# DLRM top tower: embedding lookups, pairwise dot products and a three-layer MLP

A Trainium2 kernel in raw Bass, and a series of changes to it. Each change is traced through the code, then its result is given.

The kernel works through 2048 samples in eight blocks of 256. Embedding features reach `XT` through the two `psA` banks, either from indirect DMA rows that the tensor engine transposes or from one-hot products with tables split into high and low parts. `phase_b` forms Gram matrices of four samples at a time in `psG`, and `phase_c`, one block behind, transposes their columns into `pairs` and runs the three layers through the two `psC` banks in 16 units per block. The vector and scalar engines empty the banks, the sync and gpsimd queues load data. Explicit semaphores such as `a_full`, `a_done`, `c_full` and `c_done` order every hand-over; block 7's `phase_c` runs alone in a tail.

## The inputs

The reference program's inputs, by name, type and shape:

~~~text
r_bottom_output: float32 [2048, 128]
ids: int32 [2048, 26]
tbl_0: float32 [12500, 128]
tbl_1: float32 [1250, 128]
tbl_2: float32 [12500, 128]
tbl_3: float32 [1250, 128]
tbl_4: float32 [125000, 128]
tbl_5: float32 [12500, 128]
tbl_6: float32 [1000, 128]
tbl_7: float32 [1000, 128]
tbl_8: float32 [1000, 128]
tbl_9: float32 [1000, 128]
tbl_10: float32 [1000, 128]
tbl_11: float32 [12500, 128]
tbl_12: float32 [1000, 128]
tbl_13: float32 [12500, 128]
tbl_14: float32 [12500, 128]
tbl_15: float32 [12500, 128]
tbl_16: float32 [1000, 128]
tbl_17: float32 [1250, 128]
tbl_18: float32 [1250, 128]
tbl_19: float32 [1250, 128]
tbl_20: float32 [12500, 128]
tbl_21: float32 [1000, 128]
tbl_22: float32 [1000, 128]
tbl_23: float32 [1250, 128]
tbl_24: float32 [1250, 128]
tbl_25: float32 [1000, 128]
W_top1: float32 [479, 512]
b_top1: float32 [512]
W_top2: float32 [512, 256]
b_top2: float32 [256]
W_top3: float32 [256, 1]
~~~

## The kernel

This version passes the check below.

~~~python
import concourse.bass as bass
from concourse import mybir
from contextlib import ExitStack
TABLES = 26
F = TABLES + 1
D = 128
BATCH = 2048
N1, N2 = 512, 256
S, J = 4, 64
BLOCK = S * J
BLOCKS = BATCH // BLOCK
HALVES = BLOCK // 128
GM = S * F
GW = F - 1
ONEHOT = [6, 7, 8, 9, 10, 12]
RAW = 3
VP, VK = 125, 8
BUFFER = [0, 1, 2, 3, 0, 1, 2, 3, 2]
ROWS = [(0, 1), (2, 3), (4, 5), (11, 13), (14, 15), (17, 18), (16, 21), (19, 20), (22, 23), (24, 25)]
NO, NR = len(ONEHOT), len(ROWS)
EXTRA = 6
SHARED = 8
SHARED_TABLE = NO + 2
BY_ONEHOT = ONEHOT + list(ROWS[EXTRA]) + [ROWS[SHARED][0]]
GROUPS = [(g, 3) for g in range(1, 25, 3)] + [(25, 2)]
def group_columns():
    at, out = 0, []
    for g, n in GROUPS:
        out.append(at)
        at += n * (g + n - 1)
    return out, at
GROUP_AT, ZUSED = group_columns()
ZC = 3
ZW = ZC * 128
A_UNITS = [[("onehot", n) for n in range(NO // 2)],
           [("rows", p) for p in range(7)] + [("bottom", 0)] + [("rows", p) for p in range(7, NR)]]
NA = [len(units) for units in A_UNITS]
C_UNITS = [("columns", q) for q in range(9)] + [("chunk", c) for c in range(ZC)] + \
          [("layer1", 0), ("layer1", 1), ("layer2", 0), ("layer3", 0)]
NC = len(C_UNITS) // 2
NHI = ZC + 4
GSETS = 8
STEPS = [("rows", 0), ("onehot", 0), ("C", 0), ("C", 1), ("rows", 1), ("C", 2), ("C", 3), ("onehot", (1, 0, 4)),
         ("C", 4), ("C", 5), ("onehot", (1, 4, 8)), ("C", 6), ("C", 7), ("rows", 2), ("onehot", (2, 0, 4)), ("C", 8),
         ("rows", 3), ("onehot", (2, 4, 8)), ("C", 9), ("rows", 4), ("C", 10), ("onehot", 3), ("C", 11), ("rows", 5),
         ("C", 12), ("rows", 6), ("C", 13), ("bottom", 0), ("onehot", 4), ("C", 14), ("rows", 7), ("onehot", (5, 0, 4)),
         ("rows", 8), ("onehot", (5, 4, 8)), ("rows", 9), ("C", 15)] + [("B", k) for k in range(GSETS)]
FIRST_STEPS = [("onehot", 0), ("rows", 0), ("onehot", 1), ("rows", 1), ("onehot", 2), ("rows", 2), ("onehot", 3),
               ("rows", 3), ("onehot", 4), ("rows", 4), ("onehot", 5), ("rows", 5), ("rows", EXTRA), ("bottom", 0)] + \
              [("rows", p) for p in range(EXTRA + 1, NR)] + [("B", k) for k in range(GSETS)]
LAST_OF_UNIT = [(1, 4, 8), 3, (5, 4, 8)]
ALL = range(VK)
MAKE = {("C", 0): [(2, 0, range(0, 4))], ("C", 1): [(2, 0, [4, 5])], ("C", 3): [(2, 0, [6, 7])], ("C", 12): [(4, 0, ALL)], ("C", 13): [(5, 0, ALL)],
        ("bottom", 0): [(SHARED_TABLE, 0, ALL)], ("rows", 7): [(3, 1, ALL)], ("C", 15): [(0, 1, ALL)],
        **{("B", k): [(1, 1, [k])] for k in range(GSETS)}}
MADE_AHEAD = (3, 0, 1)
def dlrm_tower(nc, bottom, ids, ids_by_table, tables, w1, b1, w2, b2, w3, identity, vocab, out):
    fp32, fp32r, i32 = mybir.dt.float32, mybir.dt.float32r, mybir.dt.int32
    ALU = mybir.AluOpType
    ACT = mybir.ActivationFunctionType
    ctx = ExitStack()
    with ctx:
        def sb(name, shape, dt=fp32):
            return ctx.enter_context(nc.sbuf_tensor(name, shape, dt))
        def pb(name, shape):
            return ctx.enter_context(nc.psum_tensor(name, shape, fp32))
        def sem(name):
            return ctx.enter_context(nc.semaphore(name))
        idx = [sb(f"idx{i}", [128, HALVES, TABLES], i32) for i in range(2)]
        rows = sb("rows", [128, NR, 2, HALVES, D])
        bottom_rows = sb("bottom_rows", [128, HALVES, D])
        ids_bc = sb("ids_bc", [128, len(BY_ONEHOT), BLOCK], i32)
        onehot = sb("onehot", [128, max(BUFFER) + 1, VK, BLOCK], fp32r)
        table_hi = sb("table_hi", [128, NO, VK * D], fp32r)
        table_lo = sb("table_lo", [128, NO, VK * D], fp32r)
        vocab_sb = sb("vocab_sb", [128, VK])
        ident = sb("ident", [128, 128])
        XT = sb("XT", [128, J, S, F])
        bottom_hi = sb("bottom_hi", [128, BLOCK], fp32r)
        bottom_lo = sb("bottom_lo", [128, BLOCK], fp32r)
        gram = sb("gram", [GM, J, GW])
        pairs = sb("pairs", [J, S, ZW])
        pairs_hi = sb("pairs_hi", [128, ZC, BLOCK], fp32r)
        pairs_lo = sb("pairs_lo", [128, ZC, BLOCK], fp32r)
        h1_hi = sb("h1_hi", [128, N1 // 128, BLOCK], fp32r)
        h1_lo = sb("h1_lo", [128, N1 // 128, BLOCK], fp32r)
        h2 = sb("h2", [128, N2 // 128, BLOCK])
        h1 = h2
        y = sb("y", [1, 2, BLOCK])
        w1_hi = sb("w1_hi", [128, N1 // 128, N1], fp32r)
        w1_lo = sb("w1_lo", [128, N1 // 128, N1], fp32r)
        w2_hi = sb("w2_hi", [128, N1 // 128, N2], fp32r)
        w2_lo = sb("w2_lo", [128, N1 // 128, N2], fp32r)
        w3_sb = sb("w3_sb", [128, N2 // 128])
        b1_sb = sb("b1_sb", [128, N1 // 128])
        b2_sb = sb("b2_sb", [128, N2 // 128])
        with nc.sbuf_tensor("raw", [128, RAW, VK * D], fp32) as raw:
            pass
        shared = sb("shared", [128, 2, VK * D], fp32r)
        psA = [pb(f"psA{i}", [128, 512]) for i in range(2)]
        psG = [pb(f"psG{i}", [128, 2, 512]) for i in range(2)]
        psC = [pb(f"psC{i}", [128, 512]) for i in range(2)]
        idx_ready = [sem(f"idx_ready{i}") for i in range(2)]
        rows_ready = [sem(f"rows_ready{p}") for p in range(NR)]
        bottom_ready = sem("bottom_ready")
        bottom_split = sem("bottom_split")
        ids_ready = [sem(f"ids_ready{i}") for i in range(len(BY_ONEHOT))]
        onehot_made = [sem(f"onehot_made{t}") for t in range(len(BY_ONEHOT))]
        onehot_used = [sem(f"onehot_used{t}") for t in range(NO)]
        raw_ready = [sem(f"raw_ready{i}") for i in range(RAW)]
        hi_made = sem("hi_made")
        raw_split = sem("raw_split")
        consts_ready = sem("consts_ready")
        vocab_ready = sem("vocab_ready")
        weights_ready = sem("weights_ready")
        pads_set = sem("pads_set")
        a_full = [sem(f"a_full{i}") for i in range(2)]
        a_done = [sem(f"a_done{i}") for i in range(2)]
        g_full = sem("g_full")
        g_part = [sem(f"g_part_{e}") for e in ("vector", "scalar")]
        g_done = [sem(f"g_done{e}") for e in ("vector", "scalar")]
        c_full = [sem(f"c_full{i}") for i in range(2)]
        c_hi_made = sem("c_hi_made")
        h1_split = sem("h1_split")
        c_done = [sem(f"c_done{i}") for i in range(2)]
        out_done = [sem(f"out_done{i}") for i in range(2)]
        XT_by_feature = XT[:, :, :, :].rearrange("p j s f -> p f s j")
        def xt_views(kind, n):
            if kind == "bottom":
                return XT_by_feature[:, 0:1, :, :], psA[1][:, 0:BLOCK].rearrange("p (f s j) -> p f s j", s=S, j=J)
            a, b = ROWS[n] if kind == "rows" else ONEHOT[2 * n:2 * n + 2]
            src = psA[kind == "rows"][:, 0:2 * BLOCK].rearrange("p (f s j) -> p f s j", s=S, j=J)
            return XT_by_feature[:, a + 1:b + 2:b - a, :, :], src
        def a_count(bank, unit, m):
            return m * NA[bank] + (A_UNITS[bank].index(unit) + 1)
        def as_register(engine, count):
            return count if isinstance(count, int) else engine.to_reg(count)
        def table_parts(t):
            if t < NO:
                return table_hi[0:VP, t, :], table_lo[0:VP, t, :]
            if t == SHARED_TABLE:
                return [shared[0:VP, i, :] for i in (0, 1)]
            at = 2 * (t - NO)
            return [w[0:VP, at:at + 2, :].rearrange("p t n -> p (t n)") for w in (w1_hi, w1_lo)]
        def two_d(w):
            return w.rearrange("p t n -> p (t n)")
        w1_pieces = w1.rearrange("(i t p) n -> i p t n", i=2, p=128)
        PIECES = [(*table_parts(t), VP) for t in range(NO + 2)] + [(two_d(w2_hi[:, :, :]), two_d(w2_lo[:, :, :]), 128)] + \
                 [(two_d(w1_hi[:, i:i + 2, :]), two_d(w1_lo[:, i:i + 2, :]), 128) for i in (0, 2)] + \
                 [(*table_parts(SHARED_TABLE), VP)]
        assert (len(PIECES) - 1) % RAW == RAW - 1
        block = ctx.enter_context(nc.Block())
        @block.sync
        def _(sp):
            def load_idx(m, at, parity):
                sp.dma_start(idx[parity][:, :, :], ids[bass.ds(at, BLOCK), :].rearrange(
                    "(h p) f -> p h f", p=128)).then_inc(idx_ready[parity], 16)
            def load_bottom(at):
                sp.dma_start(bottom_rows[:, :, :], bottom[bass.ds(at, BLOCK), :].rearrange(
                    "(h p) d -> p h d", p=128)).then_inc(bottom_ready, 16)
            def load_ids(i, at):
                sp.dma_start(ids_bc[:, i, :], ids_by_table[BY_ONEHOT[i]:BY_ONEHOT[i] + 1, bass.ds(at, BLOCK)]
                             .partition_broadcast(128)).then_inc(ids_ready[i], 16)
            def load_piece(n):
                if n >= RAW:
                    sp.wait_ge(raw_split, n - RAW + 1)
                if n < NO + 2 or n == len(PIECES) - 1:
                    src = tables[BY_ONEHOT[min(n, SHARED_TABLE)]].rearrange("(p k) d -> p (k d)", k=VK)
                    sp.dma_start(raw[0:112, n % RAW, :], src[0:112, :]).then_inc(raw_ready[n % RAW], 16)
                    sp.dma_start(raw[112:VP, n % RAW, :], src[112:VP, :]).then_inc(raw_ready[n % RAW], 16)
                else:
                    src = w1_pieces[n - NO - 3] if n > NO + 2 else w2.rearrange("(t p) n -> p t n", p=128)
                    sp.dma_start(raw[:, n % RAW, :].rearrange("p (t n) -> p t n", t=src.shape[1]),
                                 src).then_inc(raw_ready[n % RAW], 32)
            load_idx(0, 0, 0)
            load_piece(0)
            sp.dma_start(vocab_sb[0:VP, :], vocab).then_inc(vocab_ready, 16)
            load_ids(0, 0)
            load_ids(1, 0)
            load_piece(1)
            sp.dma_start(ident[:, :], identity).then_inc(consts_ready, 16)
            load_piece(2)
            for i in range(2, NO + 2):
                load_ids(i, 0)
            load_idx(1, BLOCK, 1)
            load_bottom(0)
            for n in range(RAW, NO + 2):
                load_piece(n)
            for i in (2,) + MADE_AHEAD:
                sp.wait_ge(onehot_made[i], 1)
                load_ids(i, BLOCK)
            load_ids(SHARED_TABLE, BLOCK)
            for n in range(NO + 2, len(PIECES)):
                load_piece(n)
            sp.dma_start(w3_sb[:, :], w3).then_inc(weights_ready, 16)
            sp.dma_start(b1_sb[:, :], b1).then_inc(weights_ready, 16)
            sp.dma_start(b2_sb[:, :], b2).then_inc(weights_ready, 16)
            def store_y(m, parity):
                sp.wait_ge(c_done[1], (m + 1) * NC)
                sp.dma_start(out[bass.ds(m * BLOCK, BLOCK), :].rearrange("b o -> o b"),
                             y[:, parity, :]).then_inc(out_done[parity], 16)
            def refill(m, i, odd, running=True, more=2):
                for t in (2, 4, 5)[not running:]:
                    sp.wait_ge(onehot_made[t], m + 1)
                    load_ids(t, (m + 1) * BLOCK)
                sp.wait_ge(a_full[1], a_count(1, ("bottom", 0), m))
                load_bottom((m + 1) * BLOCK)
                if odd:
                    sp.wait_ge(onehot_made[SHARED_TABLE], i + 1)
                    load_ids(SHARED_TABLE, (m + 2) * BLOCK)
                if more >= 2:
                    for t in MADE_AHEAD:
                        sp.wait_ge(onehot_made[t], m + 2)
                        load_ids(t, (m + 2) * BLOCK)
                    sp.wait_ge(rows_ready[NR - 1], (m + 1) * 64)
                    load_idx(m + 2, (m + 2) * BLOCK, odd)
                if running:
                    store_y(m - 1, 1 - odd)
            refill(0, 0, 0, running=False)
            refill(1, 0, 1)
            with sp.Fori(1, BLOCKS // 2 - 1) as i:
                refill(i * 2, i, 0)
                refill(i * 2 + 1, i, 1)
            refill(BLOCKS - 2, BLOCKS // 2 - 1, 0, more=1)
            store_y(BLOCKS - 2, 0)
            store_y(BLOCKS - 1, 1)
            for parity in range(2):
                sp.wait_ge(out_done[parity], BLOCKS // 2 * 16)
        @block.gpsimd
        def _(pool):
            def gather_block(m, parity, visit, reuse=True):
                pool.wait_ge(idx_ready[parity], (visit + 1) * 16)
                for p, pair in enumerate(ROWS):
                    if p == EXTRA and not reuse:
                        continue
                    if reuse:
                        count = as_register(pool, a_count(1, ("rows", p), m - 1))
                        pool.wait_ge(idx_ready[parity], 16)
                        pool.wait_ge(a_full[1], count)
                    for n, t in enumerate(pair):
                        if (p, n) == (SHARED, 0) and parity == 1:
                            continue
                        for h in range(HALVES):
                            nc.gpsimd.indirect_dma_start(
                                rows[:, p, n, h, :], None, tables[t],
                                bass.IndirectOffsetOnAxis(ap=idx[parity][:, h, t:t + 1], axis=0),
                            ).then_inc(rows_ready[p], 16)
            gather_block(0, 0, 0, reuse=False)
            gather_block(1, 1, 0)
            with pool.Fori(1, BLOCKS // 2) as i:
                gather_block(i * 2, 0, i)
                gather_block(i * 2 + 1, 1, i)
        @block.tensor
        def _(pe):
            def onehot_products(features, t, slices):
                for k in slices:
                    for q, part in enumerate(table_parts(t)):
                        last = nc.tensor.matmul(features, part[:, k * D:(k + 1) * D], onehot[0:VP, BUFFER[t], k, :],
                                                start=(k == 0 and q == 0), stop=(k == VK - 1 and q == 1))
                return last
            def onehot_table(t, m, first, slices=ALL):
                if 0 in slices:
                    if t % 2 == 0 and not (first and t == 0):
                        pe.wait_ge(a_done[0], a_count(0, ("onehot", t // 2), m) - 1)
                    if first:
                        pe.wait_ge(raw_split, t + 1)
                    pe.wait_ge(onehot_made[t], m + 1)
                last = onehot_products(psA[0][:, t % 2 * BLOCK:(t % 2 + 1) * BLOCK], t, slices)
                if VK - 1 in slices:
                    last.then_inc(a_full[0] if t % 2 == 1 else onehot_used[t], 1)
            def bottom_output(m, first):
                pe.wait_ge(a_done[1], a_count(1, ("bottom", 0), m) - 1)
                if first:
                    pe.wait_ge(consts_ready, 16)
                pe.wait_ge(bottom_ready, (m + 1) * 16)
                for h in range(HALVES):
                    last = nc.tensor.transpose(psA[1][:, h * 128:(h + 1) * 128], bottom_rows[:, h, :], ident[:, :])
                last.then_inc(a_full[1], 1)
            def extra_tables(m):
                pe.wait_ge(a_done[1], a_count(1, ("rows", EXTRA), m) - 1)
                for i, t in enumerate((NO, NO + 1)):
                    pe.wait_ge(raw_split, t + 1)
                    pe.wait_ge(onehot_made[t], 1)
                    last = onehot_products(psA[1][:, i * BLOCK:(i + 1) * BLOCK], t, ALL)
                last.then_inc(a_full[1], 1)
            def gathered_rows(p, m, i, odd, first):
                if not (first and p == 0):
                    pe.wait_ge(a_done[1], a_count(1, ("rows", p), m) - 1)
                if first:
                    pe.wait_ge(consts_ready, 16)
                if p == SHARED and odd:
                    pe.wait_ge(raw_split, len(PIECES))
                    pe.wait_ge(onehot_made[SHARED_TABLE], i + 1)
                    onehot_products(psA[1][:, 0:BLOCK], SHARED_TABLE, ALL)
                if p == EXTRA:
                    pe.wait_ge(rows_ready[p], m * 64)
                elif p == SHARED:
                    pe.wait_ge(rows_ready[p], i * 96 + (96 if odd else 64))
                else:
                    pe.wait_ge(rows_ready[p], (m + 1) * 64)
                for n in range(1 if p == SHARED and odd else 0, 2):
                    for h in range(HALVES):
                        last = nc.tensor.transpose(psA[1][:, (n * HALVES + h) * 128:(n * HALVES + h + 1) * 128],
                                                   rows[:, p, n, h, :], ident[:, :])
                last.then_inc(a_full[1], 1)
            def phase_b(k, m, first):
                if k == 0:
                    for i in range(2):
                        pe.wait_ge(a_done[i], (m + 1) * NA[i])
                if not first or k >= 2:
                    for e in range(2):
                        pe.wait_ge(g_done[e], m * GSETS + k - 1)
                for i in range(8):
                    last = nc.tensor.matmul(psG[k % 2][0:GM, i // 4, (i % 4) * S * GW:(i % 4 + 1) * S * GW],
                                            XT[:, 8 * k + i, :, :].rearrange("p s f -> p (s f)"), XT[:, 8 * k + i, :, 1:F],
                                            start=True, stop=True)
                last.then_inc(g_full, 1)
            def layer(out_rows, w_hi, w_lo, n, features, chunks, ends):
                columns = slice(n * 128, (n + 1) * 128)
                products = [p for t in chunks for hi, lo in [features[t]]
                            for p in ((w_hi[:, t, columns], hi), (w_hi[:, t, columns], lo), (w_lo[:, t, columns], hi))]
                for q, (w, x) in enumerate(products):
                    last = nc.tensor.matmul(out_rows, w, x, start=(ends[0] and q == 0),
                                            stop=(ends[1] and q == len(products) - 1))
                return last
            def phase_c(u, m, first):
                kind, n = C_UNITS[u]
                bank = psC[u % 2]
                bank_free = as_register(pe, m * NC + u // 2)
                if kind == "columns":
                    grams_there = as_register(pe, (m + 1) * GSETS)
                    pe.wait_ge(consts_ready, 16)
                    if n == 0:
                        for i in range(2):
                            pe.wait_ge(g_done[i], grams_there)
                elif kind == "chunk":
                    columns_there = [as_register(pe, m * NC + 5 - i) for i in range(2)]
                    pe.wait_ge(pads_set, 1)
                    if n == 0:
                        for i in range(2):
                            pe.wait_ge(c_done[i], columns_there[i])
                if not first or u >= 2:
                    pe.wait_ge(c_done[u % 2], bank_free)
                if kind == "columns":
                    g0, count = GROUPS[n]
                    for i in range(count):
                        last = nc.tensor.transpose(bank[0:J, i * GM:(i + 1) * GM], gram[:, :, g0 - 1 + i],
                                                   ident[0:GM, 0:GM])
                elif kind == "chunk":
                    for s in range(S):
                        last = nc.tensor.transpose(bank[:, s * J:(s + 1) * J], pairs[:, s, n * 128:(n + 1) * 128],
                                                   ident[0:J, 0:J])
                elif kind == "layer1":
                    if n == 0:
                        pe.wait_ge(bottom_split, m + 1)
                        if first:
                            pe.wait_ge(raw_split, len(PIECES) - 1)
                            pe.wait_ge(weights_ready, 3 * 16)
                    features = [(pairs_hi[:, t, :], pairs_lo[:, t, :]) for t in range(ZC)] + \
                               [(bottom_hi[:, :], bottom_lo[:, :])]
                    chunk_order = (ZC, 0, 1, 2)
                    for i in range(2):
                        for t in chunk_order:
                            if n == 0 and i == 0 and t < ZC:
                                unit = C_UNITS.index(("chunk", t))
                                pe.wait_ge(c_done[unit % 2], m * NC + (unit // 2 + 1))
                            last = layer(bank[:, i * BLOCK:(i + 1) * BLOCK], w1_hi, w1_lo, 2 * n + i, features,
                                         [t], (t == chunk_order[0], t == chunk_order[-1]))
                elif kind == "layer2":
                    features = [(h1_hi[:, t, :], h1_lo[:, t, :]) for t in range(N1 // 128)]
                    for i in range(2):
                        for t in range(N1 // 128):
                            if i == 0 and t % 2 == 0:
                                pe.wait_ge(h1_split, m * 2 + (t // 2 + 1))
                            elif i == 0:
                                pe.wait_ge(c_done[t // 2], m * NC + 7)
                            last = layer(bank[:, i * BLOCK:(i + 1) * BLOCK], w2_hi, w2_lo, i, features,
                                         [t], (t == 0, t == N1 // 128 - 1))
                else:
                    pe.wait_ge(c_done[0], m * NC + 8)
                    for t in range(N2 // 128):
                        last = nc.tensor.matmul(bank[0:1, 0:BLOCK], w3_sb[:, t:t + 1], h2[:, t, :],
                                                start=(t == 0), stop=(t == N2 // 128 - 1))
                last.then_inc(c_full[u % 2], 1)
            def block_steps(m, i, odd, first=False, second=False):
                for step, n in FIRST_STEPS if first else STEPS:
                    if first and (step, n) == ("rows", EXTRA):
                        extra_tables(m)
                    elif step == "onehot":
                        if isinstance(n, tuple):
                            onehot_table(n[0], m, first, range(n[1], n[2]))
                        else:
                            onehot_table(n, m, first)
                    elif step == "rows":
                        gathered_rows(n, m, i, odd, first)
                    elif step == "bottom":
                        bottom_output(m, first)
                    elif step == "B":
                        phase_b(n, m, first)
                    elif not first:
                        phase_c(n, m - 1, second)
            block_steps(0, 0, 0, first=True)
            block_steps(1, 0, 1, second=True)
            with pe.Fori(1, BLOCKS // 2) as i:
                block_steps(i * 2, i, 0)
                block_steps(i * 2 + 1, i, 1)
            for u in range(len(C_UNITS)):
                phase_c(u, BLOCKS - 1, False)
        def gram_views(k, b, s):
            rows_to = F * (s + 1)
            src = psG[k % 2][0:rows_to, b, 0:4 * S * GW].rearrange("p (j s g) -> p j s g", s=S, g=GW)[:, :, s, :]
            return gram[0:rows_to, 8 * k + 4 * b:8 * k + 4 * b + 4, :], src
        def parts(k, s, m):
            return (m * GSETS + k) * (S - 1) + (S - s)
        def pair_views(n):
            g0, count = GROUPS[n]
            width = g0 + count - 1
            src = psC[n % 2][0:J, 0:count * GM].rearrange("p (g s f) -> p g s f", s=S, f=F)[:, :, :, 0:width]
            dst = pairs[:, :, GROUP_AT[n]:GROUP_AT[n] + count * width].rearrange("p s (g f) -> p g s f", g=count)
            return dst, src
        @block.vector
        def _(dve):
            nc.vector.memset(pairs[:, :, ZUSED:], 0.0).then_inc(pads_set, 1)
            def make_onehot(t, m, slices=ALL, first=False, visit=None):
                if 0 in slices:
                    dve.wait_ge(ids_ready[t], (m + 1 if visit is None else visit + 1) * 16)
                if 0 in slices and not (first and t < 4):
                    if t == SHARED_TABLE:
                        dve.wait_ge(onehot_used[2], m + 1)
                    elif t == 2 and not first:
                        dve.wait_ge(a_full[1], a_count(1, ("rows", SHARED), m - 1))
                    elif t == 3 and not first:
                        dve.wait_ge(a_full[0], a_count(0, ("onehot", 1), m - 1))
                    elif t >= 4:
                        if t % 2 == 1:
                            dve.wait_ge(a_full[0], a_count(0, ("onehot", (t - 4) // 2), m))
                        else:
                            dve.wait_ge(onehot_used[t - 4], m + 1)
                    elif t == 0:
                        dve.wait_ge(onehot_used[4], m)
                    else:
                        dve.wait_ge(a_full[0], a_count(0, ("onehot", 2), m - 1))
                for k in slices:
                    last = nc.vector.tensor_scalar(onehot[0:VP, BUFFER[t], k, :], ids_bc[0:VP, t, :],
                                                   vocab_sb[0:VP, k:k + 1], None, ALU.is_equal)
                if VK - 1 in slices:
                    last.then_inc(onehot_made[t], 1)
            def split_piece(n):
                hi, lo, lanes = PIECES[n]
                dve.wait_ge(hi_made, n + 1)
                nc.vector.tensor_tensor(lo, raw[0:lanes, n % RAW, :], hi.bitcast(fp32),
                                        ALU.subtract).then_inc(raw_split, 1)
            def phase_a(n, m):
                dve.wait_ge(a_full[0], a_count(0, ("onehot", n), m))
                dst, src = xt_views("onehot", n)
                nc.vector.tensor_copy(dst, src).then_inc(a_done[0], 1)
            def bottom_output(m):
                dve.wait_ge(a_done[1], a_count(1, ("bottom", 0), m))
                nc.vector.tensor_tensor(bottom_lo[:, :].rearrange("p (s j) -> p s j", s=S),
                                        XT[:, :, :, 0].rearrange("p j s -> p s j"),
                                        bottom_hi[:, :].bitcast(fp32).rearrange("p (s j) -> p s j", s=S),
                                        ALU.subtract).then_inc(bottom_split, 1)
            def phase_b(k, m):
                dve.wait_ge(g_full, m * GSETS + k + 1)
                for s in reversed(range(S)):
                    dst, src = gram_views(k, 0, s)
                    if s < S - 1:
                        dve.wait_ge(g_part[0], parts(k, s + 1, m))
                    nc.vector.tensor_copy(dst, src).then_inc(g_part[0] if s else g_done[0], 1)
            def phase_c(u, m):
                kind, n = C_UNITS[u]
                if kind == "chunk":
                    dve.wait_ge(c_hi_made, m * NHI + n + 1)
                    nc.vector.tensor_tensor(pairs_lo[:, n, :], psC[u % 2][:, 0:BLOCK],
                                            pairs_hi[:, n, :].bitcast(fp32), ALU.subtract).then_inc(c_done[u % 2], 1)
                elif kind == "layer1":
                    for i in range(2):
                        dve.wait_ge(c_hi_made, m * NHI + (ZC + 2 * n + i + 1))
                        nc.vector.tensor_tensor(h1_lo[:, 2 * n + i, :], h1[:, i, :], h1_hi[:, 2 * n + i, :].bitcast(fp32),
                                                ALU.subtract).then_inc(c_done[u % 2] if i else h1_split, 1)
                elif u % 2 == 0:
                    dve.wait_ge(c_full[0], m * NC + u // 2 + 1)
                    if kind == "columns":
                        dst, src = pair_views(n)
                        last = nc.vector.tensor_copy(dst, src)
                    else:
                        for i in range(2):
                            last = nc.vector.tensor_scalar(h2[:, i, :], psC[0][:, i * BLOCK:(i + 1) * BLOCK],
                                                           b2_sb[:, i:i + 1], 0.0, ALU.add, ALU.max)
                    last.then_inc(c_done[0], 1)
            def first_block():
                dve.wait_ge(vocab_ready, 16)
                for t in range(NO + 2):
                    split_piece(t)
                    make_onehot(t, 0, first=True)
                    if t in (2, 4):
                        phase_a((t - 2) // 2, 0)
                phase_a(2, 0)
                split_piece(NO + 2)
                dve.wait_ge(a_full[1], a_count(1, ("rows", EXTRA), 0))
                bottom_output(0)
                make_onehot(3, 1)
                split_piece(NO + 3)
                make_onehot(0, 1)
                split_piece(NO + 4)
                dve.wait_ge(raw_split, len(PIECES) - 1)
                split_piece(NO + 5)
                for k in range(GSETS):
                    make_onehot(1, 1, [k])
                    phase_b(k, 0)
            def block_steps(m, i, odd, second=False, final=False):
                if second:
                    dve.wait_ge(weights_ready, 3 * 16)
                for step, n in STEPS:
                    for t, ahead, slices in MAKE.get((step, n), []):
                        if t == SHARED_TABLE:
                            if odd:
                                make_onehot(t, m, visit=i)
                        elif not (final and ahead):
                            make_onehot(t, m + ahead, slices)
                    if step == "onehot" and n in LAST_OF_UNIT:
                        phase_a(LAST_OF_UNIT.index(n), m)
                    elif step == "bottom":
                        bottom_output(m)
                    elif step == "B":
                        phase_b(n, m)
                    elif step == "C":
                        phase_c(n, m - 1)
            first_block()
            block_steps(1, 0, 1, second=True)
            with dve.Fori(1, BLOCKS // 2 - 1) as i:
                block_steps(i * 2, i, 0)
                block_steps(i * 2 + 1, i, 1)
            block_steps(BLOCKS - 2, BLOCKS // 2 - 1, 0)
            block_steps(BLOCKS - 1, BLOCKS // 2 - 1, 1, final=True)
            for u in range(len(C_UNITS)):
                phase_c(u, BLOCKS - 1)
        @block.scalar
        def _(act):
            def split_piece(n):
                hi, lo, lanes = PIECES[n]
                act.wait_ge(raw_ready[n % RAW], (n // RAW + 1) * 32)
                nc.scalar.copy(hi, raw[0:lanes, n % RAW, :]).then_inc(hi_made, 1)
            def phase_a(kind, n, m):
                act.wait_ge(a_full[1], a_count(1, (kind, n), m))
                if kind == "bottom":
                    nc.scalar.copy(bottom_hi[:, :], psA[1][:, 0:BLOCK])
                dst, src = xt_views(kind, n)
                nc.scalar.copy(dst, src).then_inc(a_done[1], 1)
            def phase_b(k, m):
                act.wait_ge(g_full, m * GSETS + k + 1)
                for s in reversed(range(S)):
                    dst, src = gram_views(k, 1, s)
                    if s < S - 1:
                        act.wait_ge(g_part[1], parts(k, s + 1, m))
                    nc.scalar.copy(dst, src).then_inc(g_part[1] if s else g_done[1], 1)
            def phase_c(u, m, visit, parity):
                kind, n = C_UNITS[u]
                if kind == "chunk":
                    act.wait_ge(c_full[u % 2], m * NC + u // 2 + 1)
                    nc.scalar.copy(pairs_hi[:, n, :], psC[u % 2][:, 0:BLOCK]).then_inc(c_hi_made, 1)
                elif kind == "layer1":
                    act.wait_ge(c_full[u % 2], m * NC + u // 2 + 1)
                    if n == 1:
                        act.wait_ge(c_done[0], m * NC + 7)
                    for i in range(2):
                        for h in (h1[:, i, :], h1_hi[:, 2 * n + i, :]):
                            last = nc.scalar.activation(h, psC[u % 2][:, i * BLOCK:(i + 1) * BLOCK],
                                                        ACT.Relu, bias=b1_sb[:, 2 * n + i:2 * n + i + 1])
                        last.then_inc(c_hi_made, 1)
                elif u % 2 == 1:
                    act.wait_ge(c_full[1], m * NC + u // 2 + 1)
                    if kind == "columns":
                        dst, src = pair_views(n)
                        last = nc.scalar.copy(dst, src)
                    else:
                        if not (isinstance(visit, int) and visit == 0):
                            act.wait_ge(out_done[parity], visit * 16)
                        last = nc.scalar.copy(y[:, parity, :], psC[1][0:1, 0:BLOCK])
                    last.then_inc(c_done[1], 1)
            def block_steps(m, i, odd, first=False, second=False):
                if second:
                    act.wait_ge(weights_ready, 3 * 16)
                if first:
                    for n in range(4):
                        split_piece(n)
                SPLIT_HERE = [("rows", 1), ("rows", 2), ("rows", 3), ("rows", 4), ("rows", EXTRA),
                              ("rows", EXTRA + 2), ("rows", EXTRA + 3), ("B", 0)]
                for step, n in FIRST_STEPS if first else STEPS:
                    if first and (step, n) in SPLIT_HERE:
                        if n == 0:
                            act.wait_ge(raw_split, len(PIECES) - 2)
                        split_piece(4 + SPLIT_HERE.index((step, n)))
                    if step in ("rows", "bottom"):
                        phase_a(step, n, m)
                    elif step == "B":
                        phase_b(n, m)
                    elif step == "C" and not first:
                        phase_c(n, m - 1, i if odd else i - 1, 1 - odd)
            block_steps(0, 0, 0, first=True)
            block_steps(1, 0, 1, second=True)
            block_steps(2, 1, 0)
            block_steps(3, 1, 1)
            with act.Fori(2, BLOCKS // 2) as i:
                block_steps(i * 2, i, 0)
                block_steps(i * 2 + 1, i, 1)
            for u in range(len(C_UNITS)):
                phase_c(u, BLOCKS - 1, BLOCKS // 2 - 1, 1)
def w1_rows():
    rows = [-1] * ZW
    for (g0, count), at in zip(GROUPS, GROUP_AT):
        width = g0 + count - 1
        for i in range(count):
            for f in range(g0 + i):
                rows[at + i * width + f] = f * F - f * (f + 1) // 2 + (g0 + i - f - 1)
    pairs = F * (F - 1) // 2
    return rows + list(range(pairs, pairs + D))
def kernel(**inputs):
    import numpy as np
    import concourse.bacc as bacc
    from concourse.bass_utils import run_bass_kernel_spmd as run
    nc = bacc.Bacc("TRN2", target_bir_lowering=False, num_devices=1)
    src = np.array(w1_rows())
    w1 = np.zeros((ZW + D, N1), inputs["W_top1"].dtype)
    w1[src >= 0] = np.asarray(inputs["W_top1"])[src[src >= 0]]
    arrays = {
        "bottom": inputs["r_bottom_output"],
        "ids": inputs["ids"],
        "ids_by_table": np.asarray(inputs["ids"]).T,
        **{f"tbl_{t}": inputs[f"tbl_{t}"] for t in range(TABLES)},
        "w1": w1,
        "b1": np.asarray(inputs["b_top1"]).reshape(N1 // 128, 128).T,
        "w2": inputs["W_top2"],
        "b2": np.asarray(inputs["b_top2"]).reshape(N2 // 128, 128).T,
        "w3": np.asarray(inputs["W_top3"]).reshape(N2 // 128, 128).T,
        "identity": np.eye(128, dtype=np.float32),
        "vocab": np.arange(VP * VK, dtype=np.float32).reshape(VP, VK),
    }
    arrays = {f"in_{k}": np.ascontiguousarray(a) for k, a in arrays.items()}
    aps = {k[3:]: nc.dram_tensor(k, a.shape, mybir.dt.from_np(a.dtype), kind="ExternalInput").ap()
           for k, a in arrays.items()}
    out = nc.dram_tensor("out_y", (BATCH, 1), mybir.dt.float32, kind="ExternalOutput").ap()
    dlrm_tower(nc, aps["bottom"], aps["ids"], aps["ids_by_table"], [aps[f"tbl_{t}"] for t in range(TABLES)],
               aps["w1"], aps["b1"], aps["w2"], aps["b2"], aps["w3"], aps["identity"], aps["vocab"], out)
    return run(nc, [arrays], core_ids=[0]).results[0]["out_y"]
~~~

## The check

Each version is built for the chip and then run in the instruction-level simulator with its race detector on. The run must end, and the outputs must be finite and agree with the reference within bounds. A version can fail by a data race (a PSUM bank conflict among them), a semaphore race, a deadlock, NaN or inf, wrong values, a read of memory that it has not written, or a refusal by the build. The simulator fills memory that was never written with NaN and refuses most reads of bytes that still belong to an earlier tile.

## Change 1, to the kernel above

~~~diff
--- before.py
+++ after.py
@@ -122,6 +122,7 @@
         c_full = [sem(f"c_full{i}") for i in range(2)]
         c_hi_made = sem("c_hi_made")
         h1_split = sem("h1_split")
+        h2_half_full = sem("h2_half_full")
         c_done = [sem(f"c_done{i}") for i in range(2)]
         out_done = [sem(f"out_done{i}") for i in range(2)]
         XT_by_feature = XT[:, :, :, :].rearrange("p j s f -> p f s j")
@@ -133,6 +134,10 @@
             return XT_by_feature[:, a + 1:b + 2:b - a, :, :], src
         def a_count(bank, unit, m):
             return m * NA[bank] + (A_UNITS[bank].index(unit) + 1)
+        def c_bank(u, m):
+            if isinstance(m, int) and m == BLOCKS - 1 and u < C_UNITS.index(("layer1", 0)):
+                return (psC + psA)[u % 4]
+            return psC[u % 2]
         def as_register(engine, count):
             return count if isinstance(count, int) else engine.to_reg(count)
         def table_parts(t):
@@ -325,7 +330,8 @@
                 return last
             def phase_c(u, m, first):
                 kind, n = C_UNITS[u]
-                bank = psC[u % 2]
+                bank = c_bank(u, m)
+                four_banks = c_bank(2, m) is not psC[0] and 2 <= u < C_UNITS.index(("layer1", 0))
                 bank_free = as_register(pe, m * NC + u // 2)
                 if kind == "columns":
                     grams_there = as_register(pe, (m + 1) * GSETS)
@@ -339,7 +345,10 @@
                     if n == 0:
                         for i in range(2):
                             pe.wait_ge(c_done[i], columns_there[i])
-                if not first or u >= 2:
+                if four_banks:
+                    if u >= 4:
+                        pe.wait_ge(c_done[u % 2], m * NC + (u - 4) // 2 + 1)
+                elif not first or u >= 2:
                     pe.wait_ge(c_done[u % 2], bank_free)
                 if kind == "columns":
                     g0, count = GROUPS[n]
@@ -376,6 +385,8 @@
                                 pe.wait_ge(c_done[t // 2], m * NC + 7)
                             last = layer(bank[:, i * BLOCK:(i + 1) * BLOCK], w2_hi, w2_lo, i, features,
                                          [t], (t == 0, t == N1 // 128 - 1))
+                        if i == 0:
+                            last.then_inc(h2_half_full, 1)
                 else:
                     pe.wait_ge(c_done[0], m * NC + 8)
                     for t in range(N2 // 128):
@@ -412,10 +423,10 @@
             return gram[0:rows_to, 8 * k + 4 * b:8 * k + 4 * b + 4, :], src
         def parts(k, s, m):
             return (m * GSETS + k) * (S - 1) + (S - s)
-        def pair_views(n):
+        def pair_views(n, m):
             g0, count = GROUPS[n]
             width = g0 + count - 1
-            src = psC[n % 2][0:J, 0:count * GM].rearrange("p (g s f) -> p g s f", s=S, f=F)[:, :, :, 0:width]
+            src = c_bank(n, m)[0:J, 0:count * GM].rearrange("p (g s f) -> p g s f", s=S, f=F)[:, :, :, 0:width]
             dst = pairs[:, :, GROUP_AT[n]:GROUP_AT[n] + count * width].rearrange("p s (g f) -> p g s f", g=count)
             return dst, src
         @block.vector
@@ -471,7 +482,7 @@
                 kind, n = C_UNITS[u]
                 if kind == "chunk":
                     dve.wait_ge(c_hi_made, m * NHI + n + 1)
-                    nc.vector.tensor_tensor(pairs_lo[:, n, :], psC[u % 2][:, 0:BLOCK],
+                    nc.vector.tensor_tensor(pairs_lo[:, n, :], c_bank(u, m)[:, 0:BLOCK],
                                             pairs_hi[:, n, :].bitcast(fp32), ALU.subtract).then_inc(c_done[u % 2], 1)
                 elif kind == "layer1":
                     for i in range(2):
@@ -479,12 +490,16 @@
                         nc.vector.tensor_tensor(h1_lo[:, 2 * n + i, :], h1[:, i, :], h1_hi[:, 2 * n + i, :].bitcast(fp32),
                                                 ALU.subtract).then_inc(c_done[u % 2] if i else h1_split, 1)
                 elif u % 2 == 0:
-                    dve.wait_ge(c_full[0], m * NC + u // 2 + 1)
                     if kind == "columns":
-                        dst, src = pair_views(n)
+                        dve.wait_ge(c_full[0], m * NC + u // 2 + 1)
+                        dst, src = pair_views(n, m)
                         last = nc.vector.tensor_copy(dst, src)
                     else:
                         for i in range(2):
+                            if i == 0:
+                                dve.wait_ge(h2_half_full, m + 1)
+                            else:
+                                dve.wait_ge(c_full[0], m * NC + u // 2 + 1)
                             last = nc.vector.tensor_scalar(h2[:, i, :], psC[0][:, i * BLOCK:(i + 1) * BLOCK],
                                                            b2_sb[:, i:i + 1], 0.0, ALU.add, ALU.max)
                     last.then_inc(c_done[0], 1)
@@ -558,7 +573,7 @@
                 kind, n = C_UNITS[u]
                 if kind == "chunk":
                     act.wait_ge(c_full[u % 2], m * NC + u // 2 + 1)
-                    nc.scalar.copy(pairs_hi[:, n, :], psC[u % 2][:, 0:BLOCK]).then_inc(c_hi_made, 1)
+                    nc.scalar.copy(pairs_hi[:, n, :], c_bank(u, m)[:, 0:BLOCK]).then_inc(c_hi_made, 1)
                 elif kind == "layer1":
                     act.wait_ge(c_full[u % 2], m * NC + u // 2 + 1)
                     if n == 1:
@@ -571,7 +586,7 @@
                 elif u % 2 == 1:
                     act.wait_ge(c_full[1], m * NC + u // 2 + 1)
                     if kind == "columns":
-                        dst, src = pair_views(n)
+                        dst, src = pair_views(n, m)
                         last = nc.scalar.copy(dst, src)
                     else:
                         if not (isinstance(visit, int) and visit == 0):
~~~

The change spreads the last block's column and chunk units over `psC` and `psA` with `c_done` waits four units back, and lets `h2_half_full` release the vector engine's first layer-2 half in every block. Two things are to be checked: whether the first-half read of `psC[0]` is ordered against every tensor-engine write to that bank, and whether each `four_banks` wait covers its bank's previous reader.

Layer 2 is unit 14, so the tensor engine fills `psC[0]`: 12 matmuls into columns 0 to 255 for the first half, then 12 into columns 256 to 511. `last.then_inc(h2_half_full, 1)` rides on the twelfth, the `c_full[0]` increment on the twenty-fourth, and no wait stands before the second half. The vector engine's first `tensor_scalar` now waits only on `dve.wait_ge(h2_half_full, m + 1)`; the `c_full[0]` wait has moved into the `columns` branch and the `else`.

In block 0 the read of columns 0 to 255 is therefore released while the second half still writes the same bank on all 128 partitions. The Trainium skill's page "PSUM — Partial Sum Buffer" states that a tensor-engine write and a vector-engine read of one bank and quadrant collide even on disjoint columns.

The `four_banks` waits concern block 7 alone. Units 4 to 8 wait for the count of unit `u - 4`, the bank's previous user, and `psA` is empty after `phase_b`. The unordered pair in `psC[0]` comes first, in block 0's layer 2.

Verdict: it fails with a data race.

Result: the version failed with a data race.

~~~text
PsumBankConflict: PSUM bank conflict (core 0): DVE READ(psC0) and the earlier PE WRITE(psC0) both use PSUM bank 6, partitions 0-31, and nothing orders them: the earlier instruction is PE instruction #450 and engine DVE is only synchronized with PE instructions through #438. Two engines may not access one 2048-byte PSUM bank within the same 32-partition quadrant at the same time, reads included and whether or not their bytes overlap (here partitions 0-127 on PE and 0-127 on DVE): the bank is one single-ported RAM per partition and the hardware does not arbitrate. On trn2 the NEFF runs to completion and NRT reports TRAINIUM_NC_ERROR_TYPE_PSUM_COLLISION (NRT_EXEC_COMPLETED_WITH_ERR, code 1004), a colliding read can return corrupted data and a colliding Activation or DVE write is mostly dropped; measured for every pairing of a PE write, an Activation read or write and a DVE read or write in one block, clean across quadrants and across banks. Order the two with a semaphore wait, or put them on different banks. (neuron-cc's scheduler fences such pairs, in a pass concourse does not run; Tile serializes the accesses to each PSUM bank.)
[cut]
~~~

## Change 2, to the kernel above

~~~diff
--- before.py
+++ after.py
@@ -122,6 +122,7 @@
         c_full = [sem(f"c_full{i}") for i in range(2)]
         c_hi_made = sem("c_hi_made")
         h1_split = sem("h1_split")
+        h2_half_full = sem("h2_half_full")
         c_done = [sem(f"c_done{i}") for i in range(2)]
         out_done = [sem(f"out_done{i}") for i in range(2)]
         XT_by_feature = XT[:, :, :, :].rearrange("p j s f -> p f s j")
@@ -133,6 +134,10 @@
             return XT_by_feature[:, a + 1:b + 2:b - a, :, :], src
         def a_count(bank, unit, m):
             return m * NA[bank] + (A_UNITS[bank].index(unit) + 1)
+        def c_bank(u, m):
+            if isinstance(m, int) and m == BLOCKS - 1 and u < C_UNITS.index(("layer1", 0)):
+                return (psC + psA)[u % 4]
+            return psC[u % 2]
         def as_register(engine, count):
             return count if isinstance(count, int) else engine.to_reg(count)
         def table_parts(t):
@@ -325,7 +330,8 @@
                 return last
             def phase_c(u, m, first):
                 kind, n = C_UNITS[u]
-                bank = psC[u % 2]
+                bank = c_bank(u, m)
+                four_banks = c_bank(2, m) is not psC[0] and 2 <= u < C_UNITS.index(("layer1", 0))
                 bank_free = as_register(pe, m * NC + u // 2)
                 if kind == "columns":
                     grams_there = as_register(pe, (m + 1) * GSETS)
@@ -339,7 +345,10 @@
                     if n == 0:
                         for i in range(2):
                             pe.wait_ge(c_done[i], columns_there[i])
-                if not first or u >= 2:
+                if four_banks:
+                    if u >= 4:
+                        pe.wait_ge(c_done[u % 2], m * NC + (u - 4) // 2 + 1)
+                elif not first or u >= 2:
                     pe.wait_ge(c_done[u % 2], bank_free)
                 if kind == "columns":
                     g0, count = GROUPS[n]
@@ -376,6 +385,8 @@
                                 pe.wait_ge(c_done[t // 2], m * NC + 7)
                             last = layer(bank[:, i * BLOCK:(i + 1) * BLOCK], w2_hi, w2_lo, i, features,
                                          [t], (t == 0, t == N1 // 128 - 1))
+                        if i == 0:
+                            last.then_inc(h2_half_full, 1)
                 else:
                     pe.wait_ge(c_done[0], m * NC + 8)
                     for t in range(N2 // 128):
@@ -412,10 +423,10 @@
             return gram[0:rows_to, 8 * k + 4 * b:8 * k + 4 * b + 4, :], src
         def parts(k, s, m):
             return (m * GSETS + k) * (S - 1) + (S - s)
-        def pair_views(n):
+        def pair_views(n, m):
             g0, count = GROUPS[n]
             width = g0 + count - 1
-            src = psC[n % 2][0:J, 0:count * GM].rearrange("p (g s f) -> p g s f", s=S, f=F)[:, :, :, 0:width]
+            src = c_bank(n, m)[0:J, 0:count * GM].rearrange("p (g s f) -> p g s f", s=S, f=F)[:, :, :, 0:width]
             dst = pairs[:, :, GROUP_AT[n]:GROUP_AT[n] + count * width].rearrange("p s (g f) -> p g s f", g=count)
             return dst, src
         @block.vector
@@ -471,7 +482,7 @@
                 kind, n = C_UNITS[u]
                 if kind == "chunk":
                     dve.wait_ge(c_hi_made, m * NHI + n + 1)
-                    nc.vector.tensor_tensor(pairs_lo[:, n, :], psC[u % 2][:, 0:BLOCK],
+                    nc.vector.tensor_tensor(pairs_lo[:, n, :], c_bank(u, m)[:, 0:BLOCK],
                                             pairs_hi[:, n, :].bitcast(fp32), ALU.subtract).then_inc(c_done[u % 2], 1)
                 elif kind == "layer1":
                     for i in range(2):
@@ -481,10 +492,14 @@
                 elif u % 2 == 0:
                     dve.wait_ge(c_full[0], m * NC + u // 2 + 1)
                     if kind == "columns":
-                        dst, src = pair_views(n)
+                        dst, src = pair_views(n, m)
                         last = nc.vector.tensor_copy(dst, src)
                     else:
                         for i in range(2):
+                            if i == 0:
+                                dve.wait_ge(h2_half_full, m + 1)
+                            else:
+                                dve.wait_ge(c_full[0], m * NC + u // 2 + 1)
                             last = nc.vector.tensor_scalar(h2[:, i, :], psC[0][:, i * BLOCK:(i + 1) * BLOCK],
                                                            b2_sb[:, i:i + 1], 0.0, ALU.add, ALU.max)
                     last.then_inc(c_done[0], 1)
@@ -558,7 +573,7 @@
                 kind, n = C_UNITS[u]
                 if kind == "chunk":
                     act.wait_ge(c_full[u % 2], m * NC + u // 2 + 1)
-                    nc.scalar.copy(pairs_hi[:, n, :], psC[u % 2][:, 0:BLOCK]).then_inc(c_hi_made, 1)
+                    nc.scalar.copy(pairs_hi[:, n, :], c_bank(u, m)[:, 0:BLOCK]).then_inc(c_hi_made, 1)
                 elif kind == "layer1":
                     act.wait_ge(c_full[u % 2], m * NC + u // 2 + 1)
                     if n == 1:
@@ -571,7 +586,7 @@
                 elif u % 2 == 1:
                     act.wait_ge(c_full[1], m * NC + u // 2 + 1)
                     if kind == "columns":
-                        dst, src = pair_views(n)
+                        dst, src = pair_views(n, m)
                         last = nc.scalar.copy(dst, src)
                     else:
                         if not (isinstance(visit, int) and visit == 0):
~~~

The change spreads the last block's column and chunk units over `psC` and `psA`, and adds `h2_half_full`, on which the vector engine waits after its `c_full[0]` wait in layer 2. Two things are to be checked: whether `psA` and `psC` are drained before each unit under `four_banks` rewrites them, and whether the layer-2 waits order both `psC[0]` reads after all writes to that bank.

Units 0 and 1 of block 7 wait for 56 increments of `c_done`, eight for each of seven blocks. Units 2 and 3 write `psA` without a `c_done` wait; its last readers are the `phase_a` copies, and `phase_b` at `k == 0` has already waited for `a_done` at 24 and 88, every copy of eight blocks. Units 4 to 8 wait for 57, 57, 58, 58 and 59, the counts of unit `u - 4` in the same bank. Even columns are read only by the vector engine and odd ones only by the scalar engine, both strict FIFO by the Trainium skill's page "PSUM — Partial Sum Buffer". The first chunk waits for 61 and 60, all nine columns, so every bank is drained.

For unit 14 the line `dve.wait_ge(c_full[0], m * NC + u // 2 + 1)` still heads the branch, and its increment rides on the last of 24 matmuls. Matmuls complete in program order, as that page states, so both reads follow all writes. `h2_half_full` was raised by the twelfth, so the added waits already hold.

Verdict: it passes the check.

Result: the version passed the check.

## Change 3, on top of change 2

~~~diff
--- before.py
+++ after.py
@@ -122,7 +122,6 @@
         c_full = [sem(f"c_full{i}") for i in range(2)]
         c_hi_made = sem("c_hi_made")
         h1_split = sem("h1_split")
-        h2_half_full = sem("h2_half_full")
         c_done = [sem(f"c_done{i}") for i in range(2)]
         out_done = [sem(f"out_done{i}") for i in range(2)]
         XT_by_feature = XT[:, :, :, :].rearrange("p j s f -> p f s j")
@@ -385,8 +384,6 @@
                                 pe.wait_ge(c_done[t // 2], m * NC + 7)
                             last = layer(bank[:, i * BLOCK:(i + 1) * BLOCK], w2_hi, w2_lo, i, features,
                                          [t], (t == 0, t == N1 // 128 - 1))
-                        if i == 0:
-                            last.then_inc(h2_half_full, 1)
                 else:
                     pe.wait_ge(c_done[0], m * NC + 8)
                     for t in range(N2 // 128):
@@ -496,10 +493,6 @@
                         last = nc.vector.tensor_copy(dst, src)
                     else:
                         for i in range(2):
-                            if i == 0:
-                                dve.wait_ge(h2_half_full, m + 1)
-                            else:
-                                dve.wait_ge(c_full[0], m * NC + u // 2 + 1)
                             last = nc.vector.tensor_scalar(h2[:, i, :], psC[0][:, i * BLOCK:(i + 1) * BLOCK],
                                                            b2_sb[:, i:i + 1], 0.0, ALU.add, ALU.max)
                     last.then_inc(c_done[0], 1)
~~~

The change removes the semaphore `h2_half_full`, its increment after the first layer-2 half, and the two waits inside the vector engine's layer-2 loop. Two things are to be checked: whether the remaining `c_full[0]` wait orders both `tensor_scalar` reads of `psC[0]` after the matmuls of both halves, and whether the `four_banks` waits on `c_done` still cover the previous reader of each bank.

Unit 14 writes both halves of layer 2 into `psC[0]`, 12 matmuls each. After the loop over `i`, `last.then_inc(c_full[u % 2], 1)` marks the twenty-fourth, the block's eighth increment of `c_full[0]`. The vector engine's even branch opens with a wait for `m * NC + 8`, ahead of both `tensor_scalar` reads. The Trainium skill's page "TensorE: Matmul & The Clock Gate" says that matmuls start and end in program order, so that count covers both halves. The semaphore's definition, increment and wait all go, so no name is left dangling and no wait lacks its increment.

`c_done` is untouched: `last.then_inc(c_done[0], 1)` still follows the second read, and each parity gets eight increments per block. In block 7, units 4 to 8 wait for 57, 57, 58, 58 and 59, the count of unit `u - 4`, which held the same bank of four. The first chunk's waits for 61 and 60 cover all columns. Units 2 and 3 enter `psA` after `phase_b` waited for `a_done` at 24 and 88. Every previous reader is covered.

Verdict: it passes the check.

Result: the version passed the check.

## Change 4, on top of change 3

~~~diff
--- before.py
+++ after.py
@@ -344,10 +344,7 @@
                     if n == 0:
                         for i in range(2):
                             pe.wait_ge(c_done[i], columns_there[i])
-                if four_banks:
-                    if u >= 4:
-                        pe.wait_ge(c_done[u % 2], m * NC + (u - 4) // 2 + 1)
-                elif not first or u >= 2:
+                if not first or u >= 2:
                     pe.wait_ge(c_done[u % 2], bank_free)
                 if kind == "columns":
                     g0, count = GROUPS[n]
~~~

The change drops the separate `four_banks` wait, so every unit of the last block's `phase_c` waits on `c_done` for `bank_free`, while that block still rotates over `psC` and `psA`. Two things are to be checked: whether the `bank_free` count covers the reader of the unit that last used the bank from `c_bank`, and whether `psA` is drained before units 2 and 3 write it.

The tail calls `phase_c(u, BLOCKS - 1, False)`, so `first` is false and every unit waits for `c_done[u % 2]` at `56 + u // 2`. Seven blocks gave 56 increments per parity. Before unit `u` is issued, block 7 can add only those of the `u // 2` earlier units of its parity, since a reader waits for its own unit's `c_full`. The count therefore requires every one of them, up to unit `u - 2`. The bank `(psC + psA)[u % 4]` was last used by unit `u - 4`, which is among them. For a chunk the increment sits on the vector engine's subtract, which follows the scalar engine's copy through `c_hi_made`, so both readers are counted. Units 12 and 13 return to `psC`, last used by units 8 and 9, and wait for 62, which includes them.

Units 2 and 3 are the first of the tail in `psA`. Its readers before them are the `phase_a` copies, which raise `a_done`. `phase_b` at `k == 0` waited for 24 and 88, three and eleven per block over eight blocks, so both banks are empty.

Verdict: it passes the check.

Result: the version passed the check.

## Change 5, to the kernel above

~~~diff
--- before.py
+++ after.py
@@ -133,6 +133,10 @@
             return XT_by_feature[:, a + 1:b + 2:b - a, :, :], src
         def a_count(bank, unit, m):
             return m * NA[bank] + (A_UNITS[bank].index(unit) + 1)
+        def c_bank(u, m):
+            if isinstance(m, int) and m == BLOCKS - 1 and u < C_UNITS.index(("layer1", 0)):
+                return (psC + psA)[u % 4]
+            return psC[u % 2]
         def as_register(engine, count):
             return count if isinstance(count, int) else engine.to_reg(count)
         def table_parts(t):
@@ -412,10 +416,10 @@
             return gram[0:rows_to, 8 * k + 4 * b:8 * k + 4 * b + 4, :], src
         def parts(k, s, m):
             return (m * GSETS + k) * (S - 1) + (S - s)
-        def pair_views(n):
+        def pair_views(n, m):
             g0, count = GROUPS[n]
             width = g0 + count - 1
-            src = psC[n % 2][0:J, 0:count * GM].rearrange("p (g s f) -> p g s f", s=S, f=F)[:, :, :, 0:width]
+            src = c_bank(n, m)[0:J, 0:count * GM].rearrange("p (g s f) -> p g s f", s=S, f=F)[:, :, :, 0:width]
             dst = pairs[:, :, GROUP_AT[n]:GROUP_AT[n] + count * width].rearrange("p s (g f) -> p g s f", g=count)
             return dst, src
         @block.vector
@@ -481,7 +485,7 @@
                 elif u % 2 == 0:
                     dve.wait_ge(c_full[0], m * NC + u // 2 + 1)
                     if kind == "columns":
-                        dst, src = pair_views(n)
+                        dst, src = pair_views(n, m)
                         last = nc.vector.tensor_copy(dst, src)
                     else:
                         for i in range(2):
@@ -571,7 +575,7 @@
                 elif u % 2 == 1:
                     act.wait_ge(c_full[1], m * NC + u // 2 + 1)
                     if kind == "columns":
-                        dst, src = pair_views(n)
+                        dst, src = pair_views(n, m)
                         last = nc.scalar.copy(dst, src)
                     else:
                         if not (isinstance(visit, int) and visit == 0):
~~~

The change adds `c_bank`, which maps the last block's column and chunk units onto `psC` and `psA`, and makes `pair_views` take its source from it. Two things are to be checked: whether the `c_full` waits order each `pair_views` read after the last write to the bank it names, and whether that bank is the one `phase_c` on the tensor engine fills for the same unit.

The tail passes the integer 7, so `c_bank` gives `(psC + psA)[u % 4]` for the column units. The vector engine reads units 2 and 6 from `psA[0]`, the scalar engine units 3 and 7 from `psA[1]`. Each waits for `c_full[u % 2]` at `56 + u // 2 + 1`. The tensor engine issues block 7's units only after `phase_b` waited for `a_done` at 24 and 88, so every write to `psA` has landed, and nothing writes it later. The reads are ordered and the bytes finite.

The tensor engine's `phase_c` still has `bank = psC[u % 2]`. Unit 2 is transposed into `psC[0]`, while its reader takes `psA[0]`, which holds embeddings of tables 10 and 12; `psA[1]` holds tables 24 and 25. These go into `pairs` for the groups starting at 7, 10, 19 and 22, which carry 24 + 33 + 60 + 69 = 186 of the 351 pair products. The readers still raise `c_done`, so unit 4 overwrites unit 2's unread result. Output rows 1792 to 2047 are computed from wrong interactions.

Verdict: it gives wrong values.

Result: the version gave wrong values.

~~~text
output 0 (2048, 1): relative error 7.127e-02 (under 2e-2 is asked for); farthest at (2022, 0): 0.12627454102039337 for 0.24482332170009613
~~~
